# A change to a kernel

A Trainium2 kernel in raw Bass. Each change is traced through the code before it is run; then its result is given, and at the end why.

## The inputs

From the reference program:

~~~python
kernel_name = 'mk_gnn_preln_d2_gnn_r8_e4c010'
~~~

The reference program's inputs, by name, type and shape:

~~~text
x: float32 [2500, 256]
src: int32 [40000]
dst: int32 [40000]
edge_attr_128: float32 [40000, 128]
edge_attr_64: float32 [40000, 64]
L0_gnn_W1: float32 [256, 256]
L0_gnn_att_src1: float32 [4, 64]
L0_gnn_att_dst1: float32 [4, 64]
L0_gnn_b1: float32 [256]
L0_gnn_W2: float32 [256, 256]
L0_gnn_att_src2: float32 [1, 256]
L0_gnn_att_dst2: float32 [1, 256]
L0_gnn_b2: float32 [256]
L1_gnn_W_node: float32 [256, 128]
L1_gnn_b_node: float32 [128]
L1_gnn_W_edge: float32 [128, 128]
L1_gnn_b_edge: float32 [128]
L1_gnn_W_dist: float32 [64, 128]
L1_gnn_b_dist: float32 [128]
L1_gnn_W_comb: float32 [256, 256]
~~~

## The kernel

This version passes the check below. Parts that the changes do not touch are left out, as marked.

~~~python
from contextlib import ExitStack
import concourse.bass as bass
from concourse import mybir
FP32 = mybir.dt.float32
BF16 = mybir.dt.bfloat16
FP8 = mybir.dt.float8e4
U8 = mybir.dt.uint8
I32 = mybir.dt.int32
ALU = mybir.AluOpType
ACT = mybir.ActivationFunctionType
AX_X = mybir.AxisListType.X
P = 128
N, E = 2500, 40000
D = 256
HID = 128
DE, DC = 128, 64
NT = (N + P - 1) // P
NPAD = NT * P
NLAST = N - (NT - 1) * P
TE = 128
ET = (E + TE - 1) // TE
LAST_EDGES = E - (ET - 1) * TE
ER = P
EC = 320
EP = ER * EC
ETP = EP // TE
FULL_ROWS = E // EC
HALF = 64
HALVES = 2 * EC // HALF
KEYS = 4
KEY_ROWS = ETP // KEYS
FULL_KEY_ROWS = (ET - 1) // KEYS
PAD_NODE = NPAD - 1
PAIRS = (ET + 1) // 2
TILES = 2 * PAIRS
# ... lines 36 to 42 stand in the diff
RING = BATCHES * TURN
LANDING = 32
BEHIND = 24
# ... lines 46 to 51 left out
assert all(p * BY_RING[0] >> BY_RING[1] == p // RING and p * BY_MSG[0] >> BY_MSG[1] == p // MSG_RING
# ... lines 53 to 55 left out
GROUP = 4
PAIR = 2
PER_ITER = 2 * GROUP
assert PER_ITER == TURN
FIRST_PART = 160
ATTRS = 2 * 2 * GROUP * 128
NOW_A, NOW_B = 44, 46
NB = 25
NA = N // NB
HOT = NB + NA
# ... lines 66 to 78 left out
def bcast(ap, dims):
    return bass.AP(tensor=ap.tensor, offset=ap.offset, ap=[ap.ap[0], *dims])
# ... lines 81 to 90 left out
class Room:
    def __init__(self, flat):
        self.flat, self.at = flat, 0
        self.size = flat.ap[-1][1]
    def take(self, rows, shape, dt=FP32):
        n = 1
        for d in shape:
            n *= d
        words = -(-n * (1 if dt in (U8, FP8) else 2 if dt == BF16 else 4) // 4)
        assert self.at + words <= self.size, (self.at, words, self.size)
        ap = self.flat[0:rows, self.at:self.at + words]
        self.at += words
        if dt != FP32:
            ap = ap.bitcast(dt)[:, 0:n]
        if len(shape) > 1:
            names = [f"d{i}" for i in range(len(shape))]
            ap = ap.rearrange(f"p ({' '.join(names)}) -> p {' '.join(names)}", **dict(zip(names[1:], shape[1:])))
        return ap
class Kernel:
    def __init__(self, nc, ctx):
        self.nc, self.ctx = nc, ctx
        self.sems = []
    def sb(self, name, shape, dt=FP32, ctx=None):
# ... lines 114 to 116 left out
    def sem(self, name):
        self.sems.append(self.nc.alloc_semaphore(name=name))
        return self.sems[-1]
# ... lines 120 to 128 left out
    k.ident = k.sb("ident", [P, P])
# ... lines 130 to 132 left out
    k.hot = k.sb("hot", [P, EP], U8)
# ... lines 134 to 141 left out
    k.slot = k.sb("slot", [1, STEPS // LIST, LOAD], I32)
# ... lines 143 to 154 left out
    k.w_edge_comb = k.sb("w_edge_comb", [DE, D])
    k.w_comb1 = k.sb("w_comb1", [HID, D])
    k.w_dist = k.sb("w_dist_ext", [DC + 1, HID])
    k.bias3 = k.sb("bias3", [DC + 1, D], BF16)
    k.ones3 = k.sb("ones3", [DC + 1, P], BF16)
    k.ring = k.sb("ring", [P, 2 * RING * ROW])
    k.work = k.sb("work", [P, 3900])
    k.step_ex = k.sb("step_ex", [TE, ETP * 4])
    k.bank = [k.ps(f"bank{i}", [P, 512]) for i in range(8)]
class Rows:
    def __init__(self, k, name, width):
        self.width = width
        self.ring = k.ring[:, 0:2 * RING * width].rearrange("p (s c) -> p s c", c=width)
        self.pairs = k.ring[:, 0:2 * RING * width].rearrange("p (s c) -> p s c", c=2 * width)
        self.landing = [k.sem(f"{name}landing{n}") for n in range(LANDING)]
        self.landed = k.sem(name + "landed")
# ... lines 171 to 181 left out
def prepare_edges(k, block, room, src, dst):
# ... lines 183 to 212 left out
    rows = room.take(P, [NT, TE], I32)
# ... lines 214 to 299 left out
    def _(sp):
# ... lines 301 to 329 left out
        for width, at in ((8, k.spread[4]), (2, k.spread[1])):
            sp.dma_start(at.rearrange("(p j) c -> p (j c)", p=ER).rearrange("p (n j) -> p n j", j=EC),
                         bcast(zeros, [[0, width], [1, EC]])).then_inc(k.zero_out, 16)
        sp.dma_start(k.parts_dram[ET * P:TILES * P, 0:EC], zeros).then_inc(k.zero_out, 16)
        sp.dma_start(k.parts_dram[ET * P:TILES * P, EC:D + HID], zeros[:, 0:D + HID - EC]).then_inc(k.zero_out, 16)
# ... lines 335 to 379 left out
    def early_tables(dve):
# ... lines 381 to 385 left out
        dve.tensor_scalar(k.minus_key[:, :], k.hot_key[:, :], -1.0, None, ALU.mult).then_inc(k.key_ready, 1)
# ... lines 387 to 412 left out
    def _(dve):
# ... lines 414 to 433 left out
        dve.scalar_tensor_tensor(src_f[:, 1, :], src_q, -float(NB), src_i, ALU.mult, ALU.add).then_inc(ab_ready, 1)
# ... lines 435 to 450 left out
    def beside(dve, v):
# ... lines 452 to 465 left out
        elif v == 4:
            link(dve.tensor_reduce(rowflag[:, 1:2], k.stop[:, 1:1 + EC], AX_X, ALU.min))
            dve.tensor_copy(rowflag4, bcast(rowflag, [[1, 2], [0, 4]])).then_inc(flag_ready, 1)
# ... lines 469 to 505 left out
    def find_starts(dve, part):
# ... lines 507 to 512 left out
        elif part == 2:
# ... lines 514 to 517 left out
            dve.scalar_tensor_tensor(k.start_at[:, :], has, float(SKIP), start, ALU.mult, ALU.add).then_inc(k.start_ready, 1)
# ... lines 519 to 522 left out
def at_least(eng, sem, value):
    if not isinstance(value, int) or value > 0:
        eng.wait_ge(sem, value)
def rolled(eng, n, body, by=1):
    body(0)
    if by > 1:
        rounds = (n - 2) // by
        with eng.Fori(0, rounds) as r:
            for i in range(by):
                body(by * r + i + 1)
        for it in range(by * rounds + 1, n):
            body(it)
        return
    with eng.Fori(1, n - 1) as it:
        body(it)
    body(n - 1)
# ... lines 539 to 548 left out
    for it in range(ROLLED, TURNS):
        body(it, it % BATCHES)
def still(v, n):
    return not isinstance(v, int) or v < n
# ... lines 553 to 555 left out
def load_weights(k, block, room, x, w1, att_s1, att_d1, b1, w2, att_s2, att_d2, b2, w_node, b_node, w_edge, b_edge,
                 w_dist, b_dist, w_comb):
    H = att_s1.shape[0]
# ... lines 559 to 568 left out
    preset = k.sem("w_preset")
    w1_in = k.sem("w1_in")
    loaded = k.sem("w_loaded")
    turned = k.sem("w_turned")
    turned_out = k.sem("w_turned_out")
    folded = k.sem("w_folded")
    dve_chain = k.sem("w_chain")
    k.x_in = [k.sem(f"x_in{i}") for i in range(NT // GROUP)]
# ... lines 577 to 581 left out
    def _(act):
        act.wait_ge(preset, 1)
# ... lines 584 to 590 left out
        for n in range(NT // GROUP):
            first, whole = GROUP * n, min(GROUP, NT - 1 - GROUP * n)
            act.dma_start(k.x[:, first:first + whole, :],
                          x[first * P:(first + whole) * P, :].rearrange("(i p) c -> p i c", p=P)
                          ).then_inc(k.x_in[n], 16)
        act.dma_start(k.x[0:NLAST, NT - 1, :], x[(NT - 1) * P:N, :]).then_inc(k.x_in[NT // GROUP - 1], 16)
    def other_weights(act):
# ... lines 598 to 603 left out
        act.dma_start(k.bn[:, :], everywhere(b_node, HID)).then_inc(loaded, 16)
        act.dma_start(k.w_dist[DC:DC + 1, :], b_dist.rearrange("(a n) -> a n", a=1)).then_inc(loaded, 16)
# ... lines 606 to 608 left out
        act.dma_start(k.w_comb1[:, :], w_comb[0:HID, :]).then_inc(loaded, 16)
        act.dma_start(wc2, w_comb[HID:2 * HID, :]).then_inc(loaded, 16)
        act.dma_start(we, w_edge).then_inc(loaded, 16)
        act.dma_start(k.w_dist[0:DC, :], w_dist).then_inc(loaded, 16)
    @block.vector
    def _(dve):
        link = chain(dve, dve_chain)
        links.append(link)
        dve.memset(k.x[:, NT - 1, :], 0.0).then_inc(preset, 1)
# ... lines 618 to 632 left out
    def fold_tensor(pe):
        pe.wait_ge(loaded, 16 * 14)
        pe.transpose(pt, we, k.ident[:, :]).then_inc(turned, 1)
        pe.wait_ge(turned_out, 1)
        pe.matmul(pw, wet, wc2, start=True, stop=True)
        pe.matmul(pb[0:DC + 1, :], bcast(be, [[0, DC + 1]]), wc2, start=True, stop=True).then_inc(folded, 1)
    def fold_vector(dve):
# ... lines 640 to 645 left out
        dve.wait_ge(turned, 1)
        dve.tensor_copy(wet, pt).then_inc(turned_out, 1)
# ... lines 648 to 657 left out
def project_nodes(k, name, block, room, x_in, sums_in, w, heads, table_dram, bias, bias_set=None, x_ready=None,
# ... lines 659 to 661 left out
    table = k.nodes[:, :, 0:cols]
# ... lines 663 to 671 left out
    ps_t = [k.bank[i][:, 0:2 * P].rearrange("p (c n) -> p c n", n=P) for i in range(2)]
# ... lines 673 to 687 left out
    AT_ONCE = 4
    groups = NT // AT_ONCE
    links = []
    def prepare(dve, g):
        for v in range(AT_ONCE * g, AT_ONCE * (g + 1)):
            if x_ready and v % AT_ONCE == 0:
                dve.wait_ge(x_ready[g], 32 if g == groups - 1 else 16)
            if sums_in:
                dve.wait_ge(scaled, v + 1)
            dve.bn_stats(stats[:, v, :], x_in[:, v, :]).then_inc(stat_chain, 1)
# ... lines 698 to 729 left out
    def _(act):
# ... lines 731 to 734 left out
        def body(it):
            for t in range(AT_ONCE):
                v, s = AT_ONCE * it + t, t % 2
                if v + 1 < NT:
                    relu(v + 1, 1 - s)
                act.wait_ge(h_turned, v + 1)
                at_least(act, projected, v - 1)
                act.activation(ht[:, s, :, :], ps_t[s], ACT.Copy).then_inc(ht_ready, 1)
# ... lines 743 to 747 left out
        def body_sums(it):
            for t in range(AT_ONCE):
# ... lines 750 to 753 left out
                act.activation(ht[:, s, 1, :], ps_t[s][:, 1, :], ACT.Relu, bias=k.b1[:, 1:2]).then_inc(ht_ready, 1)
# ... lines 755 to 771 left out
    def _(pe):
        def turn(v, s):
            pe.wait_ge(h_ready, v + 1)
            at_least(pe, ht_ready, v - 1)
            for c in range(2):
                last = pe.transpose(ps_t[s][:, c, :], h[:, s, c * P:(c + 1) * P], k.ident[:, :])
            last.then_inc(h_turned, 1)
# ... lines 779 to 787 left out
        def body(it):
            if middle and it == 2:
                middle(pe)
            for t in range(AT_ONCE):
                v, s = AT_ONCE * it + t, t % 2
                if not isinstance(v, int) or v + 1 < NT:
                    turn(v + 1, 1 - s)
                project(v, s)
# ... lines 796 to 801 left out
    def _(dve):
# ... lines 803 to 808 left out
        def scale(v, s):
# ... lines 810 to 812 left out
            dve.tensor_tensor(h[:, s, :].rearrange("p (h c) -> p h c", h=sums_in), sums,
                              bcast(inv[:, tile, :].rearrange("p a c -> p (a c)"), [[1, sums_in], [0, D // sums_in]]),
                              ALU.mult).then_inc(h_ready, 1)
# ... lines 816 to 821 left out
        def body(it):
            for t in range(AT_ONCE):
                v, s = AT_ONCE * it + t, t % 2
                if not norm and (not isinstance(v, int) or v + 2 < NT):
                    scale(v + 2, s)
                keep(v, s)
                if beside:
                    beside(dve, v)
        if norm:
# ... lines 831 to 833 left out
            for g in range(2, groups):
# ... lines 835 to 837 left out
            for g in range(groups):
                if 0 < g < groups - 1:
                    finish(dve, g + 1)
                body(g)
        else:
            rolled(dve, groups, body)
    return out_ready, alpha_out, stored, 16 * (NT // CH)
def edge_weights(k, name, H, block, room, alpha, table, step_ex, table_dram, rows, gathered, spread_out, attributes,
                 out_ready, alpha_out, stored, all_stored, compare_rest=None, fold=None):
    W = 2 * H
# ... lines 848 to 853 stand in the diff
    ex_rows = k.dram(name + "ex_rows", [ETP, H, TE])
    turns = room.take(P, [2, H * EC])
    sparse = turns.rearrange("p a n -> p (a n)").rearrange("p (j c) -> p j c", c=W)
# ... lines 857 to 859 left out
    parts = room.take(HOT, [3, H, NB], BF16)
# ... lines 861 to 868 left out
    if H == 1:
        start_row_i, start_row = room.take(P, [NT], I32), room.take(P, [NT])
        start_at_row, no_edges = room.take(P, [NT]), room.take(P, [NT])
        row_nodes = room.take(ER, [NT, P])
        ident_b = room.take(P, [P], BF16)
    hot = k.hot[:, :].bitcast(FP8)
    pick = [k.bank[4 + i][:, 0:G * H * NB].rearrange("p (g h b) -> p g h b", g=G, h=H) for i in range(PICKS)]
    F = turns[:, 0, :].rearrange("p (h j) -> p h j", h=H)
    max_rows = turns[:, 1, :].rearrange("p (j h) -> p j h", h=H)
# ... lines 878 to 880 left out
    as_t = free_x[:, (NT - 1) * D - ATTRS:(NT - 1) * D - ATTRS + H * EC].rearrange("p (h j) -> p h j", h=H)
    by_tile = H > 1
    ex_v = (turns.rearrange("p a n -> p (a n)")[0:KEY_ROWS, 0:KEYS * H * TE].rearrange("p (c h q) -> p c h q", c=KEYS, h=H)
            if by_tile else
            free_x[0:VP, H * EC:H * EC + VC * 2 * TE].rearrange("p (c n q) -> p c n q", c=VC, n=2))
    if H == 1:
        at = 1024
        node_rows = free_x[:, at:at + NT * P // 2].bitcast(BF16).rearrange("p (i r) -> p i r", i=NT)
# ... lines 889 to 895 stand in the diff
    ex_ps = ([k.bank[h][:, 0:ETP].rearrange("p (r c) -> p r c", c=KEYS) for h in range(H)] if by_tile else
             [k.bank[0][:, 0:STEPS * 2].rearrange("p (c v n) -> p c v n", c=VC, n=2)])
    def sem(n):
        return k.sem(name + n)
    tab_preset, tab_in, split, rows_read, summed = (sem("tab_preset"), sem("tab_in"), sem("split"), sem("rows_read"),
                                                    sem("summed"))
    first_in, sparse_in = sem("first_in"), sem("sparse_in")
    local_ready, turned, turned_used = sem("local_ready"), sem("turned"), sem("turned_used")
# ... lines 904 to 907 left out
    ex_out, ex_in, ex_turned, dve_chain = sem("ex_out"), sem("ex_in"), sem("ex_turned"), sem("chain")
    if H == 1:
        places_ready, rows_marked, rows_turned = sem("places_ready"), sem("rows_marked"), sem("rows_turned")
        rows_kept, node_picked, node_masked = sem("rows_kept"), sem("node_picked"), sem("node_masked")
    k.ex_used = sem("ex_used")
    def store_halves(eng, n):
        row, at = n // (HALVES // 2), n % (HALVES // 2) * HALF
        tiles = ex_rows.rearrange("(s c) h q -> c s h q", c=HALVES // 2)[n // 2]
        eng.dma_start(tiles[:, :, n % 2 * HALF:(n % 2 + 1) * HALF], ex[row:ER:2, :, at:at + HALF]).then_inc(ex_out, 16)
    @block.sync
    def _(sp):
        sp.wait_ge(alpha_out, 16)
        sp.wait_ge(tab_preset, 1)
        sp.dma_start(tab[NB:HOT, :, :], alpha_dram[0:N, :].rearrange("(a b) h -> a b h", b=NB)).then_inc(tab_in, 16)
        sp.wait_ge(spread_out, 16 * NT)
        sp.dma_start(sparse, spread.rearrange("(p j) c -> p j c", j=EC)).then_inc(sparse_in, 16)
# ... lines 924 to 929 stand in the diff
        if by_tile:
# ... lines 931 to 939 stand in the diff
            pool.iota(places.bitcast(I32), [[1, EC]], base=0, channel_multiplier=0).then_inc(places_ready, 1)
        pool.wait_ge(stored, all_stored)
        if compare_rest:
            pool.wait_ge(k.tile_src_ready, 1)
        for v in range(gathered):
# ... lines 945 to 950 left out
            rows.gather(k, pool, table_dram, v)
        if by_tile:
# ... lines 953 to 958 left out
        if not by_tile:
# ... lines 960 to 966 left out
    def _(act):
        if not by_tile:
            for n in range(NT // 4):
                act.wait_ge(rows_turned, n + 1)
                act.activation(row_nodes[:, 4 * n:4 * n + 4, :], ps_rows[n], ACT.Copy).then_inc(rows_kept, 1)
        act.wait_ge(score_ready, 1)
        act.activation(ex, score, ACT.Exp).then_inc(ex_ready, 1)
# ... lines 974 to 979 stand in the diff
    def _(pe):
        if not by_tile:
            pe.wait_ge(rows_marked, 1)
# ... lines 983 to 988 left out
        for g in range(groups):
# ... lines 990 to 995 left out
            at_least(pe, summed, g + 1 - PICKS)
            for j in range(G):
                columns = hot[0:HOT, (g * G + j) * P:(g * G + j + 1) * P]
                for n in range(3):
                    last = pe.matmul(pick[g % PICKS][:, j, :, :], columns, parts[:, n, :, :], start=n == 0, stop=n == 2)
            last.then_inc(rows_read, 1)
        pe.wait_ge(local_ready, 1)
        pe.matmul(small_r[0:H, 0:ER], local[:, 0, :], k.mirror[:, :], start=True, stop=True).then_inc(turned, 1)
        pe.wait_ge(turned_used, 1)
        pe.matmul(small_r[0:ER, 128:128 + H], across[:, 0, 0:ER], k.ident[0:H, 0:H], start=True,
                  stop=True).then_inc(turned, 1)
        pe.wait_ge(turned_used, 2)
        pe.matmul(small_r[0:ER, 256:256 + H], k.mirror[:, :], carry_r, start=True, stop=True).then_inc(turned, 1)
        pe.wait_ge(local_f_ready, 1)
        pe.matmul(small_f[0:H, 0:ER], local[:, 1, :], k.ident[:, :], start=True, stop=True).then_inc(turned_f, 1)
        pe.wait_ge(turned_f_used, 1)
        pe.matmul(small_f[0:ER, 128:128 + H], across[:, 1, 0:ER], k.ident[0:H, 0:H], start=True,
                  stop=True).then_inc(turned_f, 1)
        if fold:
            fold[0](pe)
# ... lines 1016 to 1024 stand in the diff
            for h in range(H):
# ... lines 1026 to 1036 stand in the diff
        link(dve.tensor_scalar(start_row_i, start_row_i, float(ROW_MUL), None, ALU.mult))
        link(dve.tensor_scalar(start_row_i, start_row_i, ROW_SHIFT, None, ALU.logical_shift_right))
        dve.tensor_scalar(no_edges, k.start_at[:, :], float(SKIP), NEG, ALU.is_ge, ALU.mult)
        dve.scalar_tensor_tensor(start_at_row, start_row_i, -float(EC), k.start_at[:, :], ALU.mult, ALU.add)
        link(dve.tensor_copy(start_row, start_row_i))
        dve.tensor_tensor(node_rows, bcast(k.iota_n[:, :], [[0, NT], [1, P]]), bcast(start_row, [[1, NT], [0, P]]),
                          ALU.is_equal).then_inc(rows_marked, 1)
        dve.wait_ge(places_ready, 1)
        link(dve.tensor_copy(places, places.bitcast(I32)))
# ... lines 1046 to 1052 stand in the diff
                dve.wait_ge(node_masked, i + 1)
                link(dve.tensor_reduce(node_max[:, i - 3:i + 1, 0], picked, AX_X, ALU.add))
        link(dve.tensor_tensor(node_max[:, :, 0], node_max[:, :, 0], no_edges, ALU.add))
    @block.vector
    def _(dve):
# ... lines 1058 to 1063 left out
        link(dve.tensor_scalar(away, k.ident[0:NB, 0:NB], -1.0, -NEG, ALU.add, ALU.mult))
        if compare_rest:
            compare_rest(dve)
        if not by_tile:
# ... lines 1068 to 1070 left out
        for n in range(3):
            once(dve.tensor_copy(parts[:, n, :, :], rest))
            if n < 2:
                once(dve.tensor_tensor(rest, rest, parts[:, n, :, :], ALU.subtract))
        dve.tensor_copy(parts[0:NB, 0, :, :], bcast(away, [[0, H], [1, NB]])).then_inc(split, 1)
        for g in range(groups):
            dve.wait_ge(rows_read, g + 1)
# ... lines 1078 to 1085 left out
        dve.wait_ge(summed, groups)
# ... lines 1087 to 1090 left out
        dve.tensor_copy(local[:, 0, :], max_rows[:, 0, :]).then_inc(local_ready, 1)
# ... lines 1092 to 1095 left out
        dve.wait_ge(turned, 1)
# ... lines 1097 to 1099 left out
        dve.wait_ge(turned, 2)
        dve.tensor_copy(carry_r, small_r[0:ER, 128:128 + H]).then_inc(turned_used, 1)
        dve.wait_ge(turned, 3)
        link(dve.tensor_copy(carry[:, 0, :], small_r[0:ER, 256:256 + H]))
        for h in range(H):
            last = dve.scalar_tensor_tensor(max_rows[:, :, h], k.open[:, 1, :], carry[:, 0, h:h + 1],
                                            max_rows[:, :, h], ALU.add, ALU.max)
# ... lines 1107 to 1123 left out
        dve.scalar_tensor_tensor(F, F, SLOPE, F, ALU.mult, ALU.max)
        link(dve.scalar_tensor_tensor(score, score, SLOPE, score, ALU.mult, ALU.max))
        link(dve.tensor_tensor(score, score, F, ALU.subtract))
# ... lines 1127 to 1133 stand in the diff
        link(dve.tensor_tensor(node_max, node_max, alpha[:, :, 0:H], ALU.max))
        dve.tensor_tensor(self_e, alpha[:, :, 0:H], alpha[:, :, H:W], ALU.add)
        link(dve.tensor_tensor(node_max, node_max, alpha[:, :, H:W], ALU.add))
# ... lines 1137 to 1161 stand in the diff
        sp.dma_start(self.sb[0:LAST_EDGES, 0, 1, 0, 0:DC], k.ed[at, :]).then_inc(self.ready[0], 16)
    def load(self, k, sp, n, g):
        at = bass.ds((self.first_tile + GROUP * n) * TE, GROUP * TE)
        sp.dma_start(self.sb[:, g, 0, :, :], k.ea[at, :].rearrange("(t p) c -> p t c", p=TE)
# ... lines 1166 to 1200 stand in the diff
            at_least(sp, turned, GROUP * (n - 1))
            attributes.load(k, sp, n, g)
        def store(n, g):
            sp.wait_ge(parts_ready, PAIR * (n + 1))
            at = bass.ds((first_tile + PAIR * n) * P, PAIR * P)
            sp.dma_start(k.parts_dram[at, :].rearrange("(t p) c -> p t c", p=P),
                         parts[:, g, :, :]).then_inc(parts_out[g], 16)
        if first_tile > 0:
            sp.wait_ge(k.ex_used, 1)
            sp.dma_start(k.x[:, 0:NT - 1, :], k.x_dram[0:(NT - 1) * P, :].rearrange("(i p) c -> p i c", p=P)
                         ).then_inc(x_in, 16)
        def body(it):
            for g in range(2):
                n = 2 * it + g
                for h in range(2):
                    store(2 * n + h, h)
                if not isinstance(n, int) or n + 2 < 2 * iters:
                    load(n + 2, g)
        rolled(sp, iters, body)
        if has_last:
            sp.wait_ge(turned, GROUP * (2 * iters - 1))
            attributes.load_last(k, sp)
            sp.wait_ge(parts_ready, PER_ITER * iters + 1)
            sp.dma_start(k.parts_dram[(ET - 1) * P:ET * P, :], parts[:, 0, 0, :]).then_inc(parts_out[0], 16)
        sp.wait_ge(parts_out[0], 16 * (2 * iters + has_last))
        sp.wait_ge(parts_out[1], 16 * 2 * iters)
        if first_tile > 0:
# ... lines 1228 to 1252 stand in the diff
            if t == 2 * RING - SPARE:
                pool.wait_ge(k.ex_used, 1)
            if t >= 2 * RING and t % 2 == 0:
                pool.wait_ge(summed, t // 2 - RING + NT)
            rows.gather(k, pool, table_dram, t)
        for t in range(TILES - BEHIND, TILES):
# ... lines 1259 to 1288 stand in the diff
                else:
                    need = pe.value_load(k.need[0:1, bass.ds(it, 1), s:s + 1].rearrange("a i s -> a (i s)"), min_val=2,
                                         max_val=TILES)
                    pe.wait_ge(rows.landed, need)
                at_least(pe, added, v + 1 - SUMS)
                pair = rows.pair(slots[s])
                for n in range(2):
# ... lines 1296 to 1312 stand in the diff
            to = acc[:, at, :].rearrange("p a c -> p (a c)")
            dve.tensor_tensor(to, ps[b], to, ALU.add).then_inc(added, 1)
        def body(it, batch):
            before = step_list(dve, regs, k.node_tile_before, it, NT)
            for s in range(TURN):
                v, m = TURN * it + s, s % MSGS
# ... lines 1319 to 1324 stand in the diff
                    if still(v, PAIRS):
                        pair = rows.pair(TURN * batch + s).rearrange("p (x c) -> p x c", c=D // H + 1)
                        weights = step_ex.rearrange("p (v n) h -> p v (n h)", n=2)[:, step, :].rearrange("p a x -> p (a x)")
                        dve.wait_ge(rows.landed, 2 * v + 2)
                        dve.tensor_tensor(pair, pair, bcast(weights, [[1, 2 * H], [0, D // H + 1]]),
                                          ALU.mult).then_inc(msg_ready, 1)
                else:
                    weights = step_ex.rearrange("p (v n) -> p v n", n=2)[:, step, :].rearrange("p a n -> p (a n)")
                    for n in range(2):
                        last = dve.tensor_scalar(onehot[:, m, n, :], k.iota_n[0:TE, :], dst[:, n:n + 1],
                                                 weights[:, n:n + 1], ALU.is_equal, ALU.mult)
                    last.then_inc(onehot_ready, 1)
                if not isinstance(v, int) or v >= SUM_LAG:
                    add(v - SUM_LAG, (s - SUM_LAG) % SUMS, bass.ds(before[s], 1))
                if first_tile > 0 and s == TURN - 1 and (not isinstance(it, int) or 0 < it <= NT):
                    dve.wait_ge(x_in, 16)
                    x_tile = k.x[:, bass.ds(it - 1, 1), :].rearrange("p a c -> p (a c)")
                    dve.tensor_tensor(x_tile, x_tile, k.b2[:, :], ALU.add)
        rolled_ring(dve, body)
        before = step_list(dve, regs[0:SUM_LAG], k.node_tile_before, STEPS // LIST, NT)
        for v in range(STEPS - SUM_LAG, STEPS):
            add(v, v % SUMS, bass.ds(before[v + SUM_LAG - STEPS], 1))
def attention_layer(k, name, H, x_in, sums_in, w, first_tile, tiles, gathered, inputs=None):
    width = D + H
    table = k.nodes[:, :, 0:width]
    alpha = k.nodes[:, :, width:width + 2 * H]
    table_dram = k.dram(name + "table_dram", [NPAD, width])
    spread_out = k.sem(name + "spread_out")
    early = Room(k.work[:, :])
    with k.nc.Block() as block:
        rows = Rows(k, name, width)
# ... lines 1356 to 1363 left out
        if inputs:
            edges_room = Room(k.ring[:, 0:(2 * RING - SPARE) * ROW])
            weights_room = Room(k.ring[:, (2 * RING - SPARE) * ROW:])
# ... lines 1367 to 1377 left out
            x_ready = k.x_in
        out_ready, alpha_out, stored, all_stored = project_nodes(k, name + "p_", block, early, x_in, sums_in, w, H,
                                                                 table_dram, ones_row, ones_set, x_ready, between,
                                                                 middle, beside, behind)
        @block.gpsimd
        def _(pool):
# ... lines 1384 to 1386 left out
            for i in range(NT):
                pool.wait_ge(out_ready, i + 1)
                pool.indirect_dma_start(k.spread[H], bass.IndirectOffsetOnAxis(ap=k.start_at[:, i:i + 1], axis=0),
# ... lines 1390 to 1400 stand in the diff
    with eng.Fori(0, (ROLLED - 1) // by) as r:
        for i in range(by):
            body(by * r + i + 1)
    for it in range(1 + (ROLLED - 1) // by * by, TURNS):
        body(it)
def edge_network(k, table_dram, out):
    acc = k.nodes[:, :, 0:D]
    HELD = TURN
# ... lines 1409 to 1411 left out
    THIRDS = MSG_RING // TURN
# ... lines 1413 to 1416 left out
    room = Room(k.ring[:, :])
    small = Room(k.work[:, :])
    with k.nc.Block() as block:
        def sem(name):
            return k.sem("e_" + name)
        node = room.take(TE, [HELD, 2, HID])
        parts = room.take(P, [HELD, 2, D + HID])
# ... lines 1424 to 1431 left out
        ps_t = [k.bank[i][:, 0:2 * TE].rearrange("p (n q) -> p n q", n=2) for i in range(2)]
# ... lines 1433 to 1437 left out
        turned = sem("turned")
        turned_out = sem("turned_out")
# ... lines 1440 to 1464 left out
            def body(it):
                for s in range(TURN):
                    v = TURN * it + s
                    if isinstance(v, int) and v < HELD:
                        continue
                    if still(v, PAIRS):
                        at_least(sp, z_ready, v + 1 - HELD)
                        load_part(sp, v, s)
# ... lines 1473 to 1500 left out
        def _(act):
            def copy_turned(v, s):
                act.wait_ge(turned, v + 1)
                at_least(act, combined, v - 1)
                act.activation(gated_t[:, s % 2, :, :], ps_t[s % 2], ACT.Copy).then_inc(turned_out, 1)
            def tanh(v, s, slot):
                act.wait_ge(z_ready, v + 1)
                at_least(act, summed, v - MSG_RING + NT)
                act.activation(msg[:, slot, :], z[:, s % 2, :], ACT.Tanh).then_inc(msg_ready, 1)
            def body(it, third):
                for s in range(TURN):
                    v = TURN * it + s
                    if still(v + 1, PAIRS):
                        copy_turned(v + 1, s + 1)
                    if (not isinstance(v, int) or v > 0) and still(v - 1, PAIRS):
                        tanh(v - 1, s + 1, (TURN * third + s - 1) % MSG_RING)
# ... lines 1517 to 1523 left out
            for g in range(FEWS):
                few = slice(FEW * g, FEW * (g + 1))
                act.wait_ge(added, final_after(g) + 1)
                act.activation(square[:, few, :], acc[:, few, :], ACT.Square).then_inc(square_ready, 1)
# ... lines 1528 to 1530 left out
        def _(pe):
            def turn(v, s):
                pe.wait_ge(gated_ready, v + 1)
                at_least(pe, turned_out, v - 1)
                for n in range(2):
                    last = pe.transpose(ps_t[s % 2][:, n, :], gated[:, s % GATED, n, :], k.ident[0:TE, 0:TE])
                last.then_inc(turned, 1)
            def combine(v, s):
                pe.wait_ge(turned_out, v + 1)
# ... lines 1540 to 1544 left out
            def scatter(v, s, slot):
                b = s % SUMS
                pe.wait_ge(msg_ready, v + 1 if still(v, PAIRS) else PAIRS)
# ... lines 1548 to 1558 left out
            def body(it):
                slots = step_list(pe, regs, k.msg_slot, it, MSG_RING)
                for s in range(TURN):
                    v = TURN * it + s
                    if still(v + 1, PAIRS):
                        turn(v + 1, s + 1)
                    if still(v, PAIRS):
                        combine(v, s)
                    if not isinstance(v, int) or v >= PLACE_LAG:
                        scatter(v - PLACE_LAG, (s - PLACE_LAG) % TURN, slots[s])
# ... lines 1569 to 1574 left out
        def _(dve):
            link = chain(dve, dve_chain)
            regs = [dve.alloc_register(f"e_tile{s}") for s in range(LIST)]
            def gate(v, s, it):
# ... lines 1579 to 1582 left out
                dve.tensor_tensor(gated[:, s % GATED, :, :], node[:, r, :, :], parts[0:TE, r, :, D:D + HID],
                                  ALU.mult).then_inc(gated_ready, 1)
# ... lines 1585 to 1590 left out
            def place(v, s):
                at_least(dve, summed, v + 1 - MSGS)
                dst = step_dst[:, bass.ds(v, 1), :].rearrange("p a n -> p (a n)")
                dve.tensor_tensor(onehot[:, s % MSGS, :, :], bcast(k.iota_n[0:TE, :], [[0, 2], [1, P]]),
                                  bcast(dst, [[1, 2], [0, P]]), ALU.is_equal).then_inc(onehot_ready, 1)
# ... lines 1596 to 1600 left out
            def body(it):
                before = step_list(dve, regs, k.node_tile_before, it, NT)
                for s in range(TURN):
                    v = TURN * it + s
                    if still(v + 2, PAIRS):
                        gate(v + 2, s + 2, it + (s + 2) // TURN)
                    if still(v, PAIRS):
                        add_part(v, s)
                    if still(v, PAIRS):
                        place(v, s)
                    if not isinstance(v, int) or v >= SUM_LAG:
                        add(v - SUM_LAG, (s - SUM_LAG) % TURN, bass.ds(before[s], 1))
                    for g in range(FEWS):
                        if isinstance(v, int) and v == final_after(g) + 4:
                            reduce(g)
                        if isinstance(v, int) and v == final_after(g) + 7:
                            finish(g)
# ... lines 1618 to 1655 left out
        k.ea, k.ed, k.x_dram = edge_attr_128, edge_attr_64, x
# ... lines 1657 to 1678 left out
~~~

## The check

Each version is built for the chip and then run in the instruction-level simulator with its race detector on. The run must end, and the outputs must be finite and agree with the reference within bounds. A version can fail by a data race, a semaphore race, a deadlock, NaN or inf, wrong values, a read of memory that it has not written, or a refusal by the build. The simulator fills memory that was never written with NaN and refuses most reads of bytes that still belong to an earlier tile.

## Change 1, to the kernel above

~~~diff
--- before.py
+++ after.py
@@ -36,7 +36,8 @@
 STEPS = PAIRS + NT - 1
 TURN = 8
 TURNS = STEPS // TURN
-ROLLED = 19
+ROLLED = 17
+AHEAD_A, AHEAD_B = 2, 1
 VC = 2
 VP = STEPS // VC
 BATCHES = 5
@@ -848,6 +849,7 @@
     G = 500 // (H * NB)
     groups = EC // G
     PICKS = 4
+    NODE_PICKS = 2
     alpha_dram = k.alpha_dram[H]
     spread = k.spread[H]
     max_rows_dram = k.dram(name + "max_rows", [EP, H])
@@ -889,7 +891,7 @@
         places = free_x[:, at + NT * P // 2:at + NT * P // 2 + EC]
         picked = free_x[:, (NT - 1) * D - 4 * EC:].rearrange("p (i j) -> p i j", j=EC)
         ps_rows = [k.bank[i][:, 0:4 * P].rearrange("p (i n) -> p i n", i=4) for i in range(5)]
-        ps_node = [k.bank[4 + i][:, 0:EC] for i in range(PICKS)]
+        ps_node = [k.bank[2 + i][:, 0:EC] for i in range(NODE_PICKS)]
     own, own_d = full[:, 0:H, :], full[:, H:W, :]
     score = ex = own
     small_r, small_f = k.bank[0], k.bank[1]
@@ -924,6 +926,12 @@
         if by_tile:
             sp.wait_ge(max_ready, 1)
             sp.dma_start(max_rows_dram.rearrange("(p j) h -> p j h", j=EC), max_rows).then_inc(max_out, 16)
+        def load_ahead():
+            sp.wait_ge(rows_read, groups)
+            for g in range(2):
+                attributes.load(k, sp, g, g)
+        if not by_tile:
+            load_ahead()
         sp.wait_ge(ex_ready, 1)
         for n in range(HALVES // 2):
             store_halves(sp, n)
@@ -931,9 +939,7 @@
             sp.wait_ge(max_out, 16)
             sp.wait_ge(ex_out, 16 * HALVES)
             sp.dma_start(ex_v, ex_rows.rearrange("(p c) h q -> p c h q", c=KEYS)).then_inc(ex_in, 16)
-        sp.wait_ge(rows_read, groups)
-        for g in range(2):
-            attributes.load(k, sp, g, g)
+            load_ahead()
     @block.gpsimd
     def _(pool):
         if not by_tile:
@@ -974,6 +980,7 @@
         act.wait_ge(ex_ready, 1)
         for n in range(HALVES // 2, HALVES):
             store_halves(act, n)
+        attributes.copy_ahead(act)
         act.wait_ge(self_ready, 1)
         act.activation(self_x, self_e, ACT.Exp).then_inc(self_done, 1)
     @block.tensor
@@ -1016,9 +1023,11 @@
         if not by_tile:
             pe.wait_ge(max_ready, 1)
             for i in range(NT):
-                at_least(pe, node_masked, i + 1 - PICKS)
-                pe.matmul(ps_node[i % PICKS], row_nodes[:, i, :], max_rows[:, :, 0], start=True, stop=True
+                at_least(pe, node_masked, i + 1 - NODE_PICKS)
+                pe.matmul(ps_node[i % NODE_PICKS], row_nodes[:, i, :], max_rows[:, :, 0], start=True, stop=True
                           ).then_inc(node_picked, 1)
+                if i % 2 and NT - i < 2 * TURN * attributes.ahead:
+                    attributes.work_ahead(k, pe, TURN * attributes.ahead - (NT - i) // 2 - 1)
         pe.wait_ge(turned_f_used, 2)
         pe.wait_ge(ex_in, 16 if by_tile else 16 * VC)
         if by_tile:
@@ -1026,11 +1035,21 @@
                 for c in range(KEYS):
                     last = pe.transpose(ex_ps[h][:, :, c], ex_v[:, c, h, :], k.ident[0:KEY_ROWS, 0:KEY_ROWS])
                 last.then_inc(ex_turned, 1)
+            for u in range(TURN * attributes.ahead):
+                attributes.work_ahead(k, pe, u)
         else:
             for c in range(VC):
                 for n in range(2):
                     last = pe.transpose(ex_ps[0][:, c, :, n], ex_v[:, c, n, :], k.ident[0:VP, 0:VP])
             last.then_inc(ex_turned, 1)
+    def keep_weights(dve):
+        for h in range(H):
+            dve.wait_ge(ex_turned, h + 1)
+            if by_tile:
+                last = dve.tensor_copy(step_ex[:, :, h], ex_ps[h].rearrange("p r c -> p (r c)"))
+            else:
+                last = dve.tensor_copy(step_ex, ex_ps[h].rearrange("p c v n -> p (c v n)"))
+        last.then_inc(k.ex_used, 1)
     def mark_rows(dve, link):
         link(dve.tensor_scalar(start_row_i, k.start_at[:, :], 6, None, ALU.logical_shift_right))
         dve.tensor_copy(ident_b, k.ident[:, :])
@@ -1046,7 +1065,7 @@
     def pick_nodes(dve, link):
         for i in range(NT):
             dve.wait_ge(node_picked, i + 1)
-            last = dve.scalar_tensor_tensor(picked[:, i % 4, :], places, start_at_row[:, i:i + 1], ps_node[i % PICKS],
+            last = dve.scalar_tensor_tensor(picked[:, i % 4, :], places, start_at_row[:, i:i + 1], ps_node[i % NODE_PICKS],
                                             ALU.is_equal, ALU.mult)
             last.then_inc(node_masked, 1)
             if i % 4 == 3:
@@ -1127,7 +1146,9 @@
         dve.sem_inc(score_ready, 1)
         if fold:
             fold[1](dve)
+        attributes.set_ones(dve)
         if by_tile:
+            keep_weights(dve)
             dve.wait_ge(max_in, 16 * NT)
         else:
             pick_nodes(dve, link)
@@ -1137,25 +1158,35 @@
         dve.scalar_tensor_tensor(node_max, node_max, SLOPE, node_max, ALU.mult, ALU.max)
         link(dve.scalar_tensor_tensor(self_e, self_e, SLOPE, self_e, ALU.mult, ALU.max))
         dve.tensor_tensor(self_e, self_e, node_max, ALU.subtract).then_inc(self_ready, 1)
+        if not by_tile:
+            keep_weights(dve)
         dve.wait_ge(self_done, 1)
         dve.wait_ge(stored, all_stored)
-        for h in range(H):
-            loop = table[:, :, h * (D // H + 1):(h + 1) * (D // H + 1)]
-            dve.tensor_tensor(loop, loop, bcast(self_x[:, :, h], [[H, NT], [0, D // H + 1]]), ALU.mult)
-        for h in range(H):
-            dve.wait_ge(ex_turned, h + 1)
-            if by_tile:
-                last = dve.tensor_copy(step_ex[:, :, h], ex_ps[h].rearrange("p r c -> p (r c)"))
-            else:
-                last = dve.tensor_copy(step_ex, ex_ps[h].rearrange("p c v n -> p (c v n)"))
-        last.then_inc(k.ex_used, 1)
+    def self_loop(dve, i):
+        loop = table[:, i, :].rearrange("p (h c) -> p h c", h=H)
+        dve.tensor_tensor(loop, loop, bcast(self_x[:, i, :], [[1, H], [0, D // H + 1]]), ALU.mult)
+    return self_loop
 class Attributes:
-    def __init__(self, k, name, first_tile):
-        self.first_tile = first_tile
-        room = (k.x[0:TE, 0:NT - 1, :].rearrange("p i c -> p (i c)")[:, (NT - 1) * D - ATTRS:] if first_tile == 0
-                else k.hot[0:TE, 0:4 * ATTRS].bitcast(FP32))
+    def __init__(self, k, name, first_tile, ahead):
+        self.first_tile, self.ahead = first_tile, ahead
+        bytes_of_x = (NT - 1) * D - ATTRS
+        if first_tile == 0:
+            room = k.x[0:TE, 0:NT - 1, :].rearrange("p i c -> p (i c)")[:, bytes_of_x:]
+            products = Room(k.work[:, :])
+        else:
+            room = k.hot[0:TE, 0:4 * ATTRS].bitcast(FP32)
+            products = Room(k.hot[:, 4 * ATTRS:8 * ATTRS].bitcast(FP32))
         self.sb = room.rearrange("p (g n t c) -> p g n t c", g=2, n=2, t=GROUP)
+        self.turned_sb = products.take(DE, [2, 2, P])
+        self.parts = products.take(P, [2, PAIR, D + HID])
+        self.used = products.at
+        self.ps_t = [k.bank[4 + i][:, 0:2 * P].rearrange("p (n c) -> p n c", c=P) for i in range(2)]
+        self.ps_p = [k.bank[6 + i][:, 0:D + HID] for i in range(2)]
         self.ready = [k.sem(f"{name}attrs_in{g}") for g in range(2)]
+        self.preset_zero, self.preset = k.sem(name + "preset_zero"), k.sem(name + "preset")
+        self.turned, self.turned_out = k.sem(name + "turned"), k.sem(name + "turned_out")
+        self.parts_made, self.parts_ready = k.sem(name + "parts_made"), k.sem(name + "parts_ready")
+        self.parts_out = [k.sem(f"{name}parts_out{g}") for g in range(2)]
     def load_last(self, k, sp):
         at = bass.ds((ET - 1) * TE, LAST_EDGES)
         sp.dma_start(self.sb[0:LAST_EDGES, 0, 0, 0, :], k.ea[at, :]).then_inc(self.ready[0], 16)
@@ -1166,35 +1197,77 @@
                      ).then_inc(self.ready[g], 16)
         sp.dma_start(self.sb[:, g, 1, :, 0:DC], k.ed[at, :].rearrange("(t p) c -> p t c", p=TE)
                      ).then_inc(self.ready[g], 16)
-def sum_messages(k, name, H, block, room, table_dram, acc, step_ex, rows, gathered, attributes, first_tile, tiles):
+    def set_ones(self, dve):
+        for n in range(2):
+            dve.memset(self.sb[:, n, 1, :, DC:], 0.0).then_inc(self.preset_zero, 1)
+        dve.wait_ge(self.preset_zero, 2)
+        dve.memset(self.sb[:, 0, 1, :, DC:DC + 1], 1.0).then_inc(self.preset, 1)
+        dve.memset(self.sb[:, 1, 1, :, DC:DC + 1], 1.0).then_inc(self.preset, 1)
+    def turn(self, k, pe, u, j, it):
+        if isinstance(u, int) and u == 0:
+            pe.wait_ge(self.preset, 2)
+        pe.wait_ge(self.ready[j // GROUP], 32 * it + 32)
+        at_least(pe, self.turned_out, u - 1)
+        for n in range(2):
+            last = pe.transpose(self.ps_t[j % 2][:, n, 0:TE], self.sb[:, j // GROUP, n, j % GROUP, :],
+                                k.ident[0:TE, 0:TE])
+        last.then_inc(self.turned, 1)
+    def products(self, k, pe, u, j):
+        pe.wait_ge(self.turned_out, u + 1)
+        at_least(pe, self.parts_ready, u - 1)
+        ea_t, ed_t = self.turned_sb[:, j % 2, 0, :], self.turned_sb[0:DC + 1, j % 2, 1, :]
+        pe.matmul(self.ps_p[j % 2][:, 0:D], k.ones3[:, :], k.bias3[:, :], start=True, stop=False)
+        pe.matmul(self.ps_p[j % 2][:, 0:D], ea_t, k.w_edge_comb[:, :], start=False, stop=True)
+        pe.matmul(self.ps_p[j % 2][:, D:D + HID], ed_t, k.w_dist[:, :], start=True, stop=True
+                  ).then_inc(self.parts_made, 1)
+    def work_ahead(self, k, pe, u):
+        if u == 0:
+            self.turn(k, pe, 0, 0, 0)
+        if u + 1 < TURN * self.ahead:
+            self.turn(k, pe, u + 1, (u + 1) % TURN, (u + 1) // TURN)
+        self.products(k, pe, u, u % TURN)
+    def copy_turned(self, act, u, j):
+        act.wait_ge(self.turned, u + 1)
+        at_least(act, self.parts_made, u - 1)
+        act.activation(self.turned_sb[:, j % 2, :, 0:TE], self.ps_t[j % 2][:, :, 0:TE], ACT.Copy).then_inc(self.turned_out, 1)
+    def copy_parts(self, act, u, j, it):
+        act.wait_ge(self.parts_made, u + 1)
+        slot = j // PAIR % 2
+        if j % PAIR == 0:
+            at_least(act, self.parts_out[slot], 16 * (2 * it + j // GROUP))
+        act.activation(self.parts[:, slot, j % PAIR, :], self.ps_p[j % 2], ACT.Copy).then_inc(self.parts_ready, 1)
+    def copy_turn(self, act, it):
+        for j in range(PER_ITER):
+            self.copy_turned(act, PER_ITER * it + j, j)
+            self.copy_parts(act, PER_ITER * it + j, j, it)
+    def copy_ahead(self, act):
+        n = TURN * self.ahead
+        self.copy_turned(act, 0, 0)
+        for u in range(n):
+            if u + 1 < n:
+                self.copy_turned(act, u + 1, (u + 1) % TURN)
+            self.copy_parts(act, u, u % TURN, u // TURN)
+def sum_messages(k, name, H, block, room, table_dram, acc, step_ex, rows, gathered, attributes, first_tile, tiles,
+                 self_loop):
     cols = D + H
     SUMS = 4
     iters = tiles // PER_ITER
     has_last = tiles % PER_ITER
-    assert has_last in (0, 1) and ROLLED <= iters and iters + has_last < TURNS
+    ahead = attributes.ahead
+    assert has_last in (0, 1) and ROLLED + ahead <= iters and iters + has_last < TURNS
     def sem(n):
         return k.sem(name + n)
     MSGS = 4
     onehot = room.take(TE, [MSGS, 2, P])
     step_dst = k.step_dst[:, :].rearrange("p (v n) -> p v n", n=2)
     ps = [k.bank[i][:, 0:cols] for i in range(SUMS)]
-    attrs = attributes.sb
-    attrs_t = room.take(DE, [2, 2, P])
-    parts = room.take(P, [2, PAIR, D + HID])
-    ps_t = [k.bank[4 + i][:, 0:2 * P].rearrange("p (n c) -> p n c", c=P) for i in range(2)]
-    ps_p = [k.bank[6 + i][:, 0:D + HID] for i in range(2)]
+    parts, parts_ready, parts_out, turned = (attributes.parts, attributes.parts_ready, attributes.parts_out,
+                                             attributes.turned)
     onehot_ready = sem("onehot_ready")
     msg_ready = sem("msg_ready")
     summed = sem("summed_step")
     added = sem("added")
-    preset = sem("preset")
-    preset_zero = sem("preset_zero")
     x_in = sem("x_in")
-    turned = sem("turned")
-    turned_out = sem("turned_out")
-    parts_made = sem("parts_made")
-    parts_ready = sem("parts_ready")
-    parts_out = [sem(f"parts_out{g}") for g in range(2)]
     @block.sync
     def _(sp):
         def load(n, g):
@@ -1228,25 +1301,12 @@
             sp.wait_ge(x_in, 16)
     @block.scalar
     def _(act):
-        act.wait_ge(k.ex_used, 1)
-        def copy_turned(u, j):
-            act.wait_ge(turned, u + 1)
-            at_least(act, parts_made, u - 1)
-            act.activation(attrs_t[:, j % 2, :, 0:TE], ps_t[j % 2][:, :, 0:TE], ACT.Copy).then_inc(turned_out, 1)
-        def copy_parts(u, j, it):
-            act.wait_ge(parts_made, u + 1)
-            slot = j // PAIR % 2
-            if j % PAIR == 0:
-                at_least(act, parts_out[slot], 16 * (2 * it + j // GROUP))
-            act.activation(parts[:, slot, j % PAIR, :], ps_p[j % 2], ACT.Copy).then_inc(parts_ready, 1)
-        def body(it):
-            for j in range(PER_ITER):
-                copy_turned(PER_ITER * it + j, j)
-                copy_parts(PER_ITER * it + j, j, it)
-        rolled(act, iters, body)
+        with act.Fori(ahead, iters - 1) as it:
+            attributes.copy_turn(act, it)
+        attributes.copy_turn(act, iters - 1)
         if has_last:
-            copy_turned(PER_ITER * iters, 0)
-            copy_parts(PER_ITER * iters, 0, iters)
+            attributes.copy_turned(act, PER_ITER * iters, 0)
+            attributes.copy_parts(act, PER_ITER * iters, 0, iters)
     @block.gpsimd
     def _(pool):
         for t in range(gathered, TILES):
@@ -1259,30 +1319,15 @@
             rows.report(pool, t)
     @block.tensor
     def _(pe):
-        pe.wait_ge(preset, 2)
         pe.wait_ge(k.ex_used, 1)
-        def turn(u, j, it):
-            pe.wait_ge(attributes.ready[j // GROUP], 32 * it + 32)
-            at_least(pe, turned_out, u - 1)
-            for n in range(2):
-                last = pe.transpose(ps_t[j % 2][:, n, 0:TE], attrs[:, j // GROUP, n, j % GROUP, :],
-                                    k.ident[0:TE, 0:TE])
-            last.then_inc(turned, 1)
-        def products(u, j):
-            pe.wait_ge(turned_out, u + 1)
-            at_least(pe, parts_ready, u - 1)
-            ea_t, ed_t = attrs_t[:, j % 2, 0, :], attrs_t[0:DC + 1, j % 2, 1, :]
-            pe.matmul(ps_p[j % 2][:, 0:D], k.ones3[:, :], k.bias3[:, :], start=True, stop=False)
-            pe.matmul(ps_p[j % 2][:, 0:D], ea_t, k.w_edge_comb[:, :], start=False, stop=True)
-            pe.matmul(ps_p[j % 2][:, D:D + HID], ed_t, k.w_dist[:, :], start=True, stop=True
-                      ).then_inc(parts_made, 1)
         slot_regs = [pe.alloc_register(f"{name}slot{s}") for s in range(LIST)]
         def body(it, batch):
             slots = step_list(pe, slot_regs, k.slot, it, RING)
             for s in range(TURN):
                 v, b = TURN * it + s, s % SUMS
-                if still(v, tiles):
-                    turn(v, s, it)
+                u = v + TURN * ahead
+                if still(u, tiles):
+                    attributes.turn(k, pe, u, s, it + ahead)
                 pe.wait_ge(onehot_ready, v + 1)
                 if H > 1:
                     pe.wait_ge(msg_ready, v + 1 if still(v, PAIRS) else PAIRS)
@@ -1296,17 +1341,12 @@
                     last = pe.matmul(ps[b], onehot[:, s % MSGS, n, :], pair[:, n * cols:(n + 1) * cols],
                                      start=n == 0, stop=n == 1)
                 last.then_inc(summed, 1)
-                if still(v, tiles):
-                    products(v, s)
+                if still(u, tiles):
+                    attributes.products(k, pe, u, s)
         rolled_ring(pe, body)
     @block.vector
     def _(dve):
         regs = [dve.alloc_register(f"{name}tile{s}") for s in range(LIST)]
-        for n in range(2):
-            dve.memset(attrs[:, n, 1, :, DC:], 0.0).then_inc(preset_zero, 1)
-        dve.wait_ge(preset_zero, 2)
-        dve.memset(attrs[:, 0, 1, :, DC:DC + 1], 1.0).then_inc(preset, 1)
-        dve.memset(attrs[:, 1, 1, :, DC:DC + 1], 1.0).then_inc(preset, 1)
         def add(v, b, at):
             dve.wait_ge(summed, v + 1)
             at_least(dve, added, v)
@@ -1319,6 +1359,9 @@
                 step = bass.ds(v, 1)
                 dst = step_dst[:, step, :].rearrange("p a n -> p (a n)")
                 at_least(dve, summed, v + 1 - MSGS)
+                if isinstance(v, int) and v < TURN:
+                    for i in range(s * NT // TURN, (s + 1) * NT // TURN):
+                        self_loop(dve, i)
                 if H > 1:
                     dve.tensor_tensor(onehot[:, m, :, :], bcast(k.iota_n[0:TE, :], [[0, 2], [1, P]]),
                                       bcast(dst, [[1, 2], [0, P]]), ALU.is_equal).then_inc(onehot_ready, 1)
@@ -1390,11 +1433,12 @@
                                         alpha[:, i, :], None, bounds_check=EP - 1,
                                         oob_is_err=False).then_inc(spread_out, 16)
         step_ex = k.step_ex[:, :].rearrange("p (t h) -> p t h", h=H) if H > 1 else k.step_ex[:, 0:STEPS * 2]
-        attributes = Attributes(k, name, first_tile)
-        edge_weights(k, name + "w_", H, block, Room(k.work[:, :]), alpha, table, step_ex, table_dram, rows, gathered,
+        attributes = Attributes(k, name + "t_", first_tile, AHEAD_A if first_tile == 0 else AHEAD_B)
+        self_loop = edge_weights(k, name + "w_", H, block, Room(k.work[:, :]), alpha, table, step_ex, table_dram, rows, gathered,
                      spread_out, attributes, out_ready, alpha_out, stored, all_stored, compare_rest, fold)
-        sum_messages(k, name + "s_", H, block, Room(k.work[:, :]), table_dram, table, step_ex, rows, gathered,
-                     attributes, first_tile, tiles)
+        onehots = Room(k.work[:, 2048:])
+        sum_messages(k, name + "s_", H, block, onehots, table_dram, table, step_ex, rows, gathered, attributes,
+                     first_tile, tiles, self_loop)
     k.free_sems()
 def rolled_turns(eng, body, by=1):
     body(0)
~~~

### Trace

1. Hunks in order:
   - `ROLLED` becomes 17; `AHEAD_A, AHEAD_B = 2, 1`.
   - `NODE_PICKS = 2`; `ps_node` moves from banks 4-7 to banks 2-3.
   - SP: `load_ahead` runs early when `not by_tile`, and in the old place otherwise.
   - ACT: `attributes.copy_ahead(act)` is added before `self_ready`.
   - PE: `work_ahead` is added inside the node loop (H == 1) or after the `ex_ps` transposes.
   - DVE: `keep_weights` (increments `ex_used`) moves ahead of the `self_done` wait; `set_ones` moves here; the self loops become `self_loop(dve, i)`.
   - `Attributes` owns `turned_sb`, `parts`, banks 4-7 and the semaphores.
   - `sum_messages`: PE and ACT start `ahead` turns later; ACT loses its `ex_used` wait; onehots go to `k.work[:, 2048:]`.

2. Sizes. NT = 20, ET = 313, TURN = PER_ITER = 8. With `FIRST_PART = 160` as the split, the layers have 160 and 153 tiles, so iters are 20 and 19, with `has_last` 0 and 1. `ROLLED + ahead` is 19 ≤ 20 and 18 ≤ 19, so the assert holds. `products` takes 512 + 1536 = 2048 words; in `k.hot[:, 4 * ATTRS:8 * ATTRS]` that is 8192 bytes, an exact fit. The onehots need 1024 of 1852 words.

3. Layer one (H = 4): does `turned_sb`/`parts` at work words 0-2047 hit live `turns`? `ex_v` lies in words 0-2047 and is read by the PE transposes. ACT writes only after `self.turned`, which a later PE transpose raises, and the Trainium skill's TensorE page says matmuls complete in program order. The `max_rows` store is covered by `sp.wait_ge(max_out, 16)` ahead of the `ex_in` load. That closes.

4. Layer one, ones and weights. Does PE read `bias3` or the ones columns too early? `turn` at u = 0 waits `preset` 2, raised by DVE memsets issued behind `fold[1](dve)`. The fold's PSUM reads also precede those memsets in DVE's strict FIFO, so banks 4-7 are free by then.

5. Layer one, progress. ACT `copy_parts(4)` waits `parts_out[0]` ≥ 16. SP finishes `load_ahead`, and since `first_tile` is 0 goes straight to `rolled(sp, iters, body)`, whose `store(0, 0)` waits `parts_ready` 2. Both copies are made by then, so the store goes out. The second turn (u = 8) needs `ready[0]` ≥ 64: SP's `load(2, 0)` waits `turned` ≥ 4, which is met. Sixteen tiles drain without needing `ex_used`. No cycle here.

6. Layer two (H = 1, `first_tile > 0`), banks. `ps_node` on banks 2-3 reuses `ps_rows[2]` and `ps_rows[3]`. ACT evacuates those into `row_nodes`; the PE-side wait on `rows_kept` is in left-out lines. The pick banks 4-7 are drained before `dve.wait_ge(summed, groups)`, and PE passes `local_ready` afterwards, so the attribute banks are free.

7. Layer two, PE schedule. The condition is `i % 2 and NT - i < 16`, so i = 5, 7, ..., 19. The argument is u = 8 - (20 - i) // 2 - 1: i = 5 gives 8 - 7 - 1 = 0, i = 13 gives 4, i = 15 gives 5, i = 17 gives 6, i = 19 gives 7. Eight tiles, as ACT's `n = 8` expects.

8. Layer two, ACT. `copy_ahead` issues `copy_turned(0)`, then for each u `copy_turned(u + 1)` and `copy_parts(u)`.
   - u = 0 and 1: slot 0, threshold 0.
   - u = 2 and 3: slot 1, threshold 0.
   - u = 4: `copy_turned(5)` goes through, then `copy_parts(4)`: slot = 4 // 2 % 2 = 0, and `at_least(act, self.parts_out[slot], 16 * (2 * it + j // GROUP))` is 16 * (0 + 1) = 16.

   ACT stops here with `turned_out` = 6 and `parts_ready` = 4, until one store of parts completes.

9. Who raises `parts_out[0]`? Only `store` in `sum_messages` on SP, and the last-tile store after it. What precedes the first store on SP in this layer? The lines between the definition of `store` and `rolled(sp, iters, body)` are `if first_tile > 0: sp.wait_ge(k.ex_used, 1)` and the reload of `k.x`. So SP issues no store before `ex_used`.

10. Who raises `k.ex_used`? `keep_weights` on DVE. For `not by_tile` it is called after `pick_nodes(dve, link)` and after the `self_ready` subtraction, and it also waits `ex_turned`. `pick_nodes` waits `node_picked` up to 20, so PE must issue the matmuls for i = 18 and i = 19, and then the `ex_ps` transposes.

11. Can PE get there while ACT is stopped? At i = 15, `work_ahead(5)`: `turn(6)` needs `turned_out` ≥ 5 and has 6; `products(5)` needs `turned_out` ≥ 6 and `parts_ready` ≥ 4, both met. At i = 17, `work_ahead(6)`: `turn(7)` needs `turned_out` ≥ 6, met; `products(6)` runs `pe.wait_ge(self.turned_out, u + 1)` = 7. ACT's `copy_turned(6)` stands behind the stopped `copy_parts(4)`. PE stops at i = 17, before matmuls 18 and 19.

12. The cycle: ACT waits for `parts_out[0]` from SP; SP waits for `ex_used` from DVE; DVE waits for `node_picked` 19 from PE; PE waits for `turned_out` 7 from ACT. Is another increment possible? `k.ex_used` is created anew by `edge_weights` in each layer, and `parts_out` belongs to this layer's `Attributes`, so no old value helps. Even if PE passed, the `ex_used` chain would still require it to finish u = 7. Buffers hold four tiles of parts and eight are demanded ahead of the first store.

13. Remaining places, briefly. The onehots at words 2048-3071 could meet `self_x` in layer one, now read in the first turn; its placement is in lines left out, so nothing is concluded. `set_ones` in layer two writes `k.hot` after DVE has passed `rows_read` for every group, and the early load waits the same count. The `ex_used` guard of the spare ring slots still follows the fold on DVE.

14. Ranking. The layer-two cycle rests on printed counts and occurs on every schedule; the `self_x` question stays open and would show only as values. Layer one should run through, and layer two is expected to stop with ACT, SP, DVE and PE waiting on one another.

Verdict before the run: it deadlocks (chance of passing: 4 in 100).

### Result

The version deadlocked.

~~~text
DeadlockException: Deadlock detected!
simulate(): machine quiescent with 17 timeline(s) still parked — deadlock:
  core 0 I-10118: parked on SemWait { wait: SyncWait { sync_type: semaphore, id: 153, ant_name: Some("bt_turned_out"), wait_mode: sem_ge_imm, wait_value: Some(7), wait_reg: None }, receive_overhead_ns: 12 }
  core 0 I-10308: parked on SemWait { wait: SyncWait { sync_type: semaphore, id: 187, ant_name: Some("bw_node_picked"), wait_mode: sem_ge_imm, wait_value: Some(19), wait_reg: None }, receive_overhead_ns: 7 }
  core 0 I-10332: parked on SemWait { wait: SyncWait { sync_type: semaphore, id: 189, ant_name: Some("bw_ex_used"), wait_mode: sem_ge_imm, wait_value: Some(1), wait_reg: None }, receive_overhead_ns: 0 }
  core 0 I-10733: parked on SemWait { wait: SyncWait { sync_type: semaphore, id: 189, ant_name: Some("bw_ex_used"), wait_mode: sem_ge_imm, wait_value: Some(1), wait_reg: None }, receive_overhead_ns: 8 }
[cut]
~~~

## Trying a fix

Step 12 has this cycle. `bt_turned_out` 7 is PE's wait in `products(6)`, `bw_node_picked` 19 is DVE's, and SP is among those parked on `bw_ex_used` 1. The message is cut before any `parts_out` line. SP must store the first turn before its `ex_used` wait.

~~~diff
--- before.py
+++ after.py
@@ -1279,8 +1279,4 @@
             sp.dma_start(k.parts_dram[at, :].rearrange("(t p) c -> p t c", p=P),
                          parts[:, g, :, :]).then_inc(parts_out[g], 16)
-        if first_tile > 0:
-            sp.wait_ge(k.ex_used, 1)
-            sp.dma_start(k.x[:, 0:NT - 1, :], k.x_dram[0:(NT - 1) * P, :].rearrange("(i p) c -> p i c", p=P)
-                         ).then_inc(x_in, 16)
         def body(it):
             for g in range(2):
@@ -1290,4 +1286,8 @@
                 if not isinstance(n, int) or n + 2 < 2 * iters:
                     load(n + 2, g)
+            if first_tile > 0 and isinstance(it, int) and it == 0:
+                sp.wait_ge(k.ex_used, 1)
+                sp.dma_start(k.x[:, 0:NT - 1, :], k.x_dram[0:(NT - 1) * P, :].rearrange("(i p) c -> p i c", p=P)
+                             ).then_inc(x_in, 16)
         rolled(sp, iters, body)
         if has_last:
~~~

SP's `body(0)` needs only `parts_ready` 8 and `turned` 8, which the eight ahead tiles supply before `ex_used`. Its stores release ACT at u = 4 and u = 6. The reload of `k.x` keeps its guard and still precedes SP's second turn. The main risk is a second fault hidden so far, such as `self_x` under the onehots at work word 2048, whose placement is left out. Chance of passing: 82 in 100.

The patched version failed with a data race.

~~~text
RaceCondition: Single-core race (core 0)
READ(step_ex) without proper synchronization with prior op WRITE(step_ex) which is DVE instruction #966, but this READ is only synchronized with DVE instructions through #965.
Prior Instruction I-10326 : DVE TensorCopy wait:S[bw_ex_turned]>=1 out=[dt.float32@step_ex_set:[[1280, 128], [1, 352]]] in=[dt.float32@bank0_set:[[512, 128], [1, 352]]]  update:S[bw_ex_used]++1
Current Instruction I-14805 : DVE TensorScalarPtr out=[dt.float32@work_set+2048:[[3900, 128], [1, 128]]] in=[dt.float32@iota_n_set:[[128, 128], [1, 128]], dt.float32@step_dst_set:[[352, 128], [1, 1]], dt.float32@step_ex_set:[[1280, 128], [1, 1]]] op0=AluOpType.is_equal reverse0=False op1=AluOpType.mult reverse1=False apply_transpose=False is_tensor_scalar_addr=False is_scalar_tensor_tensor=False is_tensor_tensor_scan=False negate_second_output=False 
~~~

### A second try, on top of the first

The first cycle is gone: layer two now reaches its one-hot builds, so that cause held, and a fault it hid shows. DVE's #966, I-10326, is the `step_ex` copy in `keep_weights`, incrementing `bw_ex_used`. I-14805 reads `step_ex` as its scalar on the same engine, synchronized only through #965. Before change 1 DVE waited for `preset_zero` 2, raised by memsets behind that copy. The change moved `set_ones` ahead of `pick_nodes`; what follows the copy is `self_done`, which covers the subtraction before it, and `stored`. Program order does not make a read after a write safe on one engine, as the Trainium skill's VectorE page says. DVE needs a wait on the copy's own increment. The end of `keep_weights` serves both layers; in layer one later links likely cover it already.

~~~diff
--- before.py
+++ after.py
@@ -1051,4 +1051,5 @@
                 last = dve.tensor_copy(step_ex, ex_ps[h].rearrange("p c v n -> p (c v n)"))
         last.then_inc(k.ex_used, 1)
+        dve.wait_ge(k.ex_used, 1)
     def mark_rows(dve, link):
         link(dve.tensor_scalar(start_row_i, k.start_at[:, :], 6, None, ALU.logical_shift_right))
~~~

DVE waits for an increment that its own preceding copy raises, so no new cycle can form, and every later read of `step_ex` is ordered behind all H copies. The table updates by `add` follow the self loops through `onehot_ready` and `summed`. What stays open is whether `self_x` lies under the onehots from work word 2048, which would show as wrong values, and what the later edge network holds. Chance of passing: 83 in 100.

The patched version passed the check.

The passing run confirms that both faults are cured; the patched version was not run on a chip. The self loops and sums, and `self_x` beside the onehots, raised no fault. The cost is that SP starts the `k.x` reload only after the second layer's first turn of stores. In layer one the added DVE wait is more order than needed. The second try's "later links likely cover it already" was a guess, but the printed lines settle it: there the subtraction that raises `self_ready` stands behind the copies, and DVE's wait for `self_done` covers it. The wait could also stand just before DVE's first turn in `sum_messages`.

## Why change 1 failed

The first rule comes from the code: an engine must not wait for an increment that can come only after a later step of its own program. Before the change no attribute tile was worked on ahead of `ex_used`, so SP's early wait for it was harmless. A chip would be harmed too, since the engines would wait on these semaphores for ever; the Trainium skill's page on hangs lists unsatisfiable semaphore waits as a cause.

The second rule: on one engine too, a read needs a wait or an explicit drain that covers the write before it. The wait for the zeroing memsets protected the `step_ex` copy only because those memsets stood behind it, and moving them took that cover away. On a chip the stale read may seldom show here, because two self loops stand between the copy and the first one-hot build, and one intervening operation removed it where it was measured. That is no guarantee, so the wait is owed.

The trace in hindsight. The forecast of a deadlock was right, and steps 8 to 12 decided it. ACT's stop at `turned_out` 6 and its wait on `parts_out[0]` are not in the printed lines and rest on the code. The sizes in step 2 and the indices in step 7 recount correctly.

The trace missed the second fault. Step 1 lists the moves of `keep_weights` and `set_ones`, and step 13 checks `set_ones` only against `k.hot`; neither asks which wait had covered the `step_ex` copy. The deadlock hid this until the first try.

Step 2 took the 160/153 split from `FIRST_PART`, whose use is not printed. Step 6 left the PE-side wait on `rows_kept` to omitted lines, and step 4 relied on unprinted fold lines.

The parked names that are printed begin with `b`, so the first layer had likely run through, as step 5 expected. Step 13's doubt about `self_x` is settled for this check by the patched version, which leaves that placement as it is and passes. Step 14 says that such an overlap would show only as values, and the second try also names wrong values. It could be reported as a race as well, since a later self loop would read bytes that a one-hot build on the same engine had written, and in the first steps no wait covers that build.

To carry over. When work is moved ahead of a phase's end, count how many items its buffer holds before the first drain, and check that the draining engine does not wait, earlier in its own program, for a semaphore that is raised only after that work. When a wait moves with it, find each earlier write that the wait had also covered, on the same engine too.
